# A change to a kernel

A Trainium2 kernel in Tile for eight cores. Each change is traced through the code before it is run; then its result is given, and at the end why.

## The reference

~~~python
import numpy as np
import jax
import jax.numpy as jnp
def _softmax(x, axis=-1):
    return jax.nn.softmax(x, axis=axis)
def _gelu(x):
    return jax.nn.gelu(x, approximate=True)
def _silu(x):
    return jax.nn.silu(x)
def _sigmoid(x):
    return jax.nn.sigmoid(x)
def _layernorm(x, axis=-1, eps=1e-05):
    m = jnp.mean(x, axis=axis, keepdims=True)
    v = jnp.var(x, axis=axis, keepdims=True)
    return (x - m) / jnp.sqrt(v + eps)
def _scatter_add(tgt, idx, src, axis=0):
    return tgt.at[idx].add(src)
def _segment_sum(src, seg, n):
    return jax.ops.segment_sum(src, seg, n)
kernel_name = 'mk_sandwich_d1_jaxref_r8_aa481d'
def setup_float32(seed: int=0):
    np.random.seed(seed)
    _w = jnp.asarray
    def _L0_attn_setup():
        import jax, jax.numpy as jnp
        import numpy as np
        B, N, C = (2, 256, 128)
        H = 16
        D = C // H
        key = jax.random.key(0)
        ks = jax.random.split(key, 5)
        s = 0.02
        return {'x': jax.random.normal(ks[0], (B, N, C), dtype=jnp.float32), 'qkv_w': jax.random.normal(ks[1], (C, 3 * C), dtype=jnp.float32) * s, 'qkv_b': jax.random.normal(ks[2], (3 * C,), dtype=jnp.float32) * s, 'proj_w': jax.random.normal(ks[3], (C, C), dtype=jnp.float32) * s, 'proj_b': jax.random.normal(ks[4], (C,), dtype=jnp.float32) * s}
    _L0_attn_in = _L0_attn_setup()
    def _L0_ffn_setup():
        import jax, jax.numpy as jnp
        import numpy as np
        D_IN, D_HID = (128, 512)
        def _ternary(key, shape):
            return jax.random.randint(key, shape, -1, 2).astype(jnp.float32)
        def _tlin(x, w, s):
            return jnp.einsum('bsi,oi->bso', x, w) * s
        key = jax.random.key(0)
        ks = jax.random.split(key, 12)
        inv = lambda fan: 1.0 / np.sqrt(fan).astype(np.float32)
        return {'x': jax.random.normal(ks[0], (4, 256, D_IN), dtype=jnp.float32), 'w1_w': _ternary(ks[1], (D_HID, D_IN)), 'w1_s': jax.random.uniform(ks[2], (D_HID,), dtype=jnp.float32) * inv(D_IN), 'w2_w': _ternary(ks[3], (D_HID, D_IN)), 'w2_s': jax.random.uniform(ks[4], (D_HID,), dtype=jnp.float32) * inv(D_IN), 'h1_w': _ternary(ks[5], (D_HID, D_HID)), 'h1_s': jax.random.uniform(ks[6], (D_HID,), dtype=jnp.float32) * inv(D_HID), 'h2_w': _ternary(ks[7], (D_HID, D_HID)), 'h2_s': jax.random.uniform(ks[8], (D_HID,), dtype=jnp.float32) * inv(D_HID), 'w3_w': _ternary(ks[9], (D_IN, D_HID)), 'w3_s': jax.random.uniform(ks[10], (D_IN,), dtype=jnp.float32) * inv(D_HID)}
    _L0_ffn_in = _L0_ffn_setup()
    _d = {'L0_attn_x': _L0_attn_in['x'], 'L0_attn_qkv_w': _L0_attn_in['qkv_w'], 'L0_attn_qkv_b': _L0_attn_in['qkv_b'], 'L0_attn_proj_w': _L0_attn_in['proj_w'], 'L0_attn_proj_b': _L0_attn_in['proj_b'], 'L0_ffn_w1_w': _L0_ffn_in['w1_w'], 'L0_ffn_w1_s': _L0_ffn_in['w1_s'], 'L0_ffn_w2_w': _L0_ffn_in['w2_w'], 'L0_ffn_w2_s': _L0_ffn_in['w2_s'], 'L0_ffn_h1_w': _L0_ffn_in['h1_w'], 'L0_ffn_h1_s': _L0_ffn_in['h1_s'], 'L0_ffn_h2_w': _L0_ffn_in['h2_w'], 'L0_ffn_h2_s': _L0_ffn_in['h2_s'], 'L0_ffn_w3_w': _L0_ffn_in['w3_w'], 'L0_ffn_w3_s': _L0_ffn_in['w3_s']}
    _x0 = _d['L0_attn_x']
    _d['L0_attn_x'] = jax.random.normal(jax.random.fold_in(jax.random.key(0), 1), (16, 512, 128), dtype=_x0.dtype)
    del _x0
    return _d
def reference_float32(L0_attn_x, L0_attn_qkv_w, L0_attn_qkv_b, L0_attn_proj_w, L0_attn_proj_b, L0_ffn_w1_w, L0_ffn_w1_s, L0_ffn_w2_w, L0_ffn_w2_s, L0_ffn_h1_w, L0_ffn_h1_s, L0_ffn_h2_w, L0_ffn_h2_s, L0_ffn_w3_w, L0_ffn_w3_s):
    def _L0_attn_ref(x, qkv_w, qkv_b, proj_w, proj_b):
        import jax, jax.numpy as jnp
        import numpy as np
        B, N, C = (2, 256, 128)
        H = 16
        D = C // H
        b, n, c = x.shape
        scale = (c // H) ** (-0.5)
        qkv = x @ qkv_w + qkv_b
        qkv = qkv.reshape(b, n, 3, H, D)
        q, k, v = jnp.moveaxis(qkv, 2, 0)
        attn = jnp.einsum('bnhd,bmhd->bhnm', q, k) * scale
        attn = jax.nn.softmax(attn, axis=-1)
        out = jnp.einsum('bhnm,bmhd->bnhd', attn, v).reshape(b, n, c)
        out = out @ proj_w + proj_b
        return out
    def _L0_ffn_ref(x, w1_w, w1_s, w2_w, w2_s, h1_w, h1_s, h2_w, h2_s, w3_w, w3_s):
        import jax, jax.numpy as jnp
        import numpy as np
        D_IN, D_HID = (128, 512)
        def _ternary(key, shape):
            return jax.random.randint(key, shape, -1, 2).astype(jnp.float32)
        def _tlin(x, w, s):
            return jnp.einsum('bsi,oi->bso', x, w) * s
        h = jax.nn.silu(_tlin(x, w1_w, w1_s)) * _tlin(x, w2_w, w2_s)
        h = jax.nn.gelu(_tlin(h, h1_w, h1_s), approximate=False)
        h = jax.nn.gelu(_tlin(h, h2_w, h2_s), approximate=False)
        return _tlin(h, w3_w, w3_s)
    x = L0_attn_x
    x = x + _layernorm(_L0_attn_ref(_layernorm(x, axis=-1), L0_attn_qkv_w, L0_attn_qkv_b, L0_attn_proj_w, L0_attn_proj_b), axis=-1)
    x = x + _layernorm(_L0_ffn_ref(_layernorm(x, axis=-1), L0_ffn_w1_w, L0_ffn_w1_s, L0_ffn_w2_w, L0_ffn_w2_s, L0_ffn_h1_w, L0_ffn_h1_s, L0_ffn_h2_w, L0_ffn_h2_s, L0_ffn_w3_w, L0_ffn_w3_s), axis=-1)
    return x
_drawn_inputs = setup_float32
def setup_float32(seed=0):
    import zlib
    import numpy as np
    out = dict(_drawn_inputs(seed))
    spreads = {}
    factors = {}
    for name, (base, spread) in spreads.items():
        noise = np.random.default_rng([zlib.crc32(name.encode()), seed]).standard_normal(out[name].shape)
        drawn = base * np.exp(spread * noise) if base else spread * noise
        out[name] = jnp.asarray(drawn.astype(out[name].dtype))
    for name, factor in factors.items():
        out[name] = (out[name] * factor).astype(out[name].dtype)
    return out
def setup_inputs():
    return {k: jnp.asarray(v).astype(jnp.bfloat16) for k, v in setup_float32(0).items()}
def reference(**inputs):
    out = reference_float32(**{k: v.astype(jnp.float32) for k, v in inputs.items()})
    return jax.tree.map(lambda v: v.astype(jnp.bfloat16), out)
~~~

## The kernel

This version passes the check below. Parts that the changes do not touch are left out, as marked.

~~~python
import numpy as np
import concourse.bass as bass
import concourse.tile as tile
from concourse import mybir
from concourse.libnrt import PhysicalAddress
from concourse.replica_groups import get_cc_xor_peer_info
from concourse.libnrt import get_dma_mask_from_physical, logical_to_physical_core_id
from concourse.masks import make_identity
F32 = mybir.dt.float32
BF = mybir.dt.bfloat16
I32 = mybir.dt.int32
AF = mybir.ActivationFunctionType
OP = mybir.AluOpType
ET = mybir.EngineType
AX = mybir.AxisListType
P = 128
C = 128
H = 16
D = 8
EPS = 1e-5
SCALE = float(D) ** -0.5
SAFE = 70.0
UNITS = ((0, 0, (0, 1)), (0, 1, (0, 1)), (1, 0, (0, 1)), (1, 1, (0,)), (1, 1, (1,)))
RANK = (
    32.09, 0.01, 33.9, 32.25, 8.27, 110.1, 2.58, 34.81, 57.52, 5.46, 115.72, 98.29, 33.25, 70.14, 36.62, 42, 72.89, 76.83, 15.5, 51.39, 8.8, 24.33,
    46.87, 26.29, 58.54, 15.24, 46.59, 4.38, 334.19, 54.99, 28.4, 41.5, 43.76, 7.67, 9.31, 16.06, 27.67, 28.16, 0.55, 35.24, 51.42, 14.3, 0, 283.31,
    50.09, 33.88, 27.2, 24.34, 32.5, 279.65, 15.61, 31.78, 63.12, 62.69, 27.02, 30.53, 392.84, 0, 41.2, 1.81, 38.5, 28.05, 347.47, 44.49, 42.04,
    41.93, 39.45, 74.06, 34.35, 322.52, 43.06, 8.74, 49.06, 59.72, 109.83, 98, 2.56, 105.3, 90.28, 104.15, 61.17, 330.36, 8.71, 83.25, 0, 70.51,
    31.34, 51.36, 30.42, 422.65, 60.41, 5.43, 62.09, 18.04, 49.89, 13.11, 2.76, 35.86, 25.35, 283.3, 40.55, 29.76, 25.84, 25.24, 65.18, 54.94, 24.88,
    26.59, 33.78, 21.84, 37.33, 119.94, 46.55, 9.66, 3.12, 10.55, 48.53, 98.21, 8.67, 51.03, 19.48, 41.73, 48.8, 34.12, 145.14, 4.7, 0.14, 9.38, 1.81,
    30.19, 63.01, 62.75, 42.96, 28.78, 45.71, 6.61, 39, 56.86, 52.88, 32.31, 0, 30.62, 6.88, 37.95, 65.21, 20.68, 45.87, 35, 7.2, 4.14, 28.7, 76.8,
    8.46, 278.92, 39.54, 44.04, 19.52, 68.91, 0, 120.18, 10.03, 58.18, 35.92, 282.79, 47.35, 22.8, 44.97, 38.72, 7.3, 10.92, 41.77, 29.78, 112.43,
    16.18, 34.33, 16.86, 53.6, 328.95, 14.44, 94.61, 45.38, 27.07, 0.1, 79.57, 62.65, 30.62, 11.4, 22.94, 30.62, 3.37, 38.44, 25.84, 47.15, 58.28,
    10.11, 28.51, 18.07, 56.82, 26.44, 48.34, 11.43, 1.87, 13.54, 37.97, 58.59, 1.23, 25.53, 392.93, 92.43, 38.59, 13.49, 30.88, 17.37, 20.58, 95.56,
    4.63, 9.91, 53.36, 29.18, 54.31, 84.32, 37.17, 32.53, 4.22, 40.25, 51.63, 90.89, 13.47, 85.29, 43.5, 47.45, 38.02, 37.68, 65.78, 55.59, 3.58,
    34.54, 33.01, 288.96, 4.7, 5.38, 36.95, 21.96, 1.57, 0.38, 8.9, 45.49, 46.02, 32.37, 13.01, 34.79, 30.18, 8.79, 36.59, 17.66, 42.23, 21.07, 39.61,
    21.85, 40.06, 41.3, 47.43, 48.92, 45.78, 87.88, 76.84, 69.58, 105.68, 35.47, 84.03, 11.45, 50.92, 58.09, 23.44, 6.97, 43.16, 20.15, 91.16, 72.34,
    42.79, 383.66, 5.62, 50.41, 43.92, 47.96, 32.66, 38.64, 45.35, 22.02, 24.31, 328.88, 13.7, 19.08, 108.2, 3.05, 71.27, 9.99, 30.75, 277.78, 105.6,
    25.44, 58.02, 50.33, 49.44, 0, 15.69, 26.18, 92.14, 60.59, 3.85, 28.91, 119.85, 39.43, 98.21, 35.94, 92.73, 21.04, 39.52, 127.77, 49.13, 14.92,
    31.42, 37.6, 11.7, 27.33, 279.88, 34.38, 337.41, 17.67, 52.79, 86.5, 58.08, 22, 37.78, 18.92, 81.09, 60.37, 39.69, 65.15, 3.61, 85.42, 40.54,
    43.01, 65.56, 14.13, 23.56, 1.11, 59.09, 93.31, 32.76, 16.06, 3.22, 13.16, 58.58, 14.87, 24.18, 58.59, 32.38, 13.61, 4.71, 14.37, 23.45, 6.72,
    25.52, 145.14, 13.65, 37.33, 102.03, 45.22, 71.24, 59.75, 30.67, 36.5, 32.56, 22.88, 122.34, 43.92, 32.33, 85.16, 25.25, 15.37, 53.62, 88.03,
    6.68, 4.58, 16.37, 14.71, 26.75, 42.51, 14.17, 33.11, 16.78, 35.85, 87.17, 30.99, 51.35, 48.49, 52.52, 37.13, 56.27, 16.3, 51.96, 47.44, 7.74,
    49.11, 24.07, 22.83, 4.94, 15.25, 43.24, 24.46, 18.55, 45.91, 4.41, 18.66, 27.79, 23.85, 18.78, 21.34, 2.86, 39.55, 118.88, 76.63, 38.57, 21.46,
    415.66, 97.01, 28.84, 399.53, 35.14, 2.2, 279.78, 28.92, 59.53, 49.47, 61.44, 60.19, 0, 39.32, 78.16, 39.28, 28.93, 51, 394.57, 34.14, 8.45,
    15.52, 335.66, 6.52, 18.64, 4.9, 0, 87.84, 43.85,
)
NCREF = []
class Op:
    def __init__(self, eng, dur, fn, deps=(), prio=50, cols=0, need=None, frees=(), mode=0):
        self.mode = mode
        self.eng = eng if isinstance(eng, tuple) else (eng,)
        self.dur, self.fn, self.prio, self.need = dur, fn, prio, need
        self.cols, self.weight = cols if isinstance(cols, tuple) else (cols, cols)
        self.deps = [d for d in deps if d is not None]
        self.frees = list(frees)
        self.banks = ()
        self.table = None
class Planner:
    HOP = {
        "ACT": {"PE": 197, "DVE": 155, "POOL": 80, "SP": 200, "ACT": 0},
        "DVE": {"PE": 197, "ACT": 142, "POOL": 70, "SP": 200, "DVE": 60},
        "PE": {"DVE": 149, "ACT": 190, "POOL": 80, "SP": 1700, "PE": 0},
        "POOL": {"PE": 197, "DVE": 155, "ACT": 180, "SP": 200, "POOL": 0},
        "SP": {"PE": 200, "DVE": 200, "ACT": 200, "POOL": 200, "SP": 0},
    }
    TICKS = {3: 3500, 4: 1500}
    def __init__(self):
        self.ops = []
        self.last = None
    def add(self, *a, **k):
        op = Op(*a, **k)
        op.id = len(self.ops)
        self.ops.append(op)
        return op
    def plan(self, t0, prio):
        free = dict(t0)
        avail = [t0["PE"]] * 8
        ticks = dict(self.TICKS)
        mode = 0
        table = "exp"
        n = len(self.ops)
        end = [None] * n
        banks = [()] * n
        wait = [len(o.deps) for o in self.ops]
        users = [[] for _ in range(n)]
        for o in self.ops:
            for d in o.deps:
                users[d.id].append(o)
        pending = {}
        def admit(o):
            e = o.eng[0]
            hop = self.HOP[e]
            r = 0
            for d in o.deps:
                r = max(r, end[d.id] + hop[d.eng[0]])
            pending[o.id] = (r, o)
        for o in self.ops:
            if not wait[o.id]:
                admit(o)
        order = []
        while pending:
            tail = self.last is not None and end[self.last.id] is not None
            cand = {}
            got = {}
            for r, o in pending.values():
# ... lines 107 to 110 left out
                if o.need:
# ... lines 112 to 116 left out
                    for b in bk:
                        if avail[b] > start:
                            start = avail[b]
                cand.setdefault(o.eng[0], []).append((start, prio[o.id], o.id, o))
            pick = None
            for c in cand.values():
                first = min(c)[0]
                x = min((y for y in c if y[0] <= first + 120), key=lambda y: (y[1], y[0], y[2]))
                limit = x[0] + (x[3].dur + x[3].cols * 0.7) * 0.6
                soon = [y for y in c if y[1] < x[1] - 5 and y[0] < limit]
                if soon:
                    x = min(soon, key=lambda y: (y[1], y[0], y[2]))
                if pick is None or x[0] < pick[0]:
                    pick = x
            if pick is None:
                return None
            start, _, k, o = pick
            del pending[k]
            if o.need:
                banks[k] = got[o.need]
                for b in banks[k]:
                    avail[b] = None
            dur = o.dur
            e = o.eng[0]
            if o.table and o.table != table:
                table = o.table
                dur += 1283
            if e == "PE":
                t = int(start // 3413.333)
                if o.mode != mode:
                    mode = o.mode
                    if start - free["PE"] < 108:
                        dur += 108 - (start - free["PE"])
                strm = o.cols * ((0.513 if ticks.get(t - 2, 0) >= 3060 else 0.417) if ticks.get(t - 1, 0) >= 3060 else 0.833)
                dur += strm
                strm = strm or dur
                for q in range(t, int((start + dur) // 3413.333) + 1):
                    part = min(start + dur, (q + 1) * 3413.333) - max(start + dur - strm, q * 3413.333)
                    if part > 0:
                        ticks[q] = ticks.get(q, 0) + o.weight * part / strm
            end[k] = start + dur
            for x in o.eng:
                free[x] = end[k]
            for f, which in o.frees:
                for b in ([banks[f.id][which]] if which is not None else banks[f.id]):
                    avail[b] = end[k] + self.HOP["PE"][e]
            order.append(o)
            for u in users[k]:
                wait[u.id] -= 1
                if not wait[u.id]:
                    admit(u)
        if len(order) < n:
            return None
        return end, order, banks
    def run(self, t0, prio=None):
        end, order, banks = self.plan(t0, prio or [o.prio for o in self.ops])
        for o in order:
            o.banks = banks[o.id]
        for o in order:
            n0 = NCREF[0].get_next_instruction_name()
            o.fn(*([o.banks] if o.need else []))
            print("MAP", o.id, n0, NCREF[0].get_next_instruction_name(), end[o.id], flush=True)
    @staticmethod
    def pick(need, avail, tail):
        if need == "pair2":
            ks = sorted((k for k in range(3) if avail[2 * k] is not None and avail[2 * k + 1] is not None),
                        key=lambda k: max(avail[2 * k], avail[2 * k + 1]))
            if len(ks) < 2:
                return None
            return (2 * ks[0], 2 * ks[0] + 1, 2 * ks[1], 2 * ks[1] + 1)
        kind, n = need
        pool = (6, 7) if kind == "m" and not tail else range(8)
        bs = sorted((b for b in pool if avail[b] is not None), key=lambda b: avail[b])
        if kind == "m" and tail and len(bs) < 4:
            return None
        return tuple(bs[:n]) if len(bs) >= n else None
def input_shard_spec():
    return {"L0_attn_x": (("core_a", "core_b", "hbm"), None, None)}
def kernel(tc, ins, outs):
    nc = tc.nc
    NCREF.append(nc)
    x_in = ins["L0_attn_x"]
    out = outs[0]
    import contextlib
    es = contextlib.ExitStack()
    with es:
        cst = es.enter_context(tc.sbuf_pool(name="cst", bufs=1))
        wk = es.enter_context(tc.sbuf_pool(name="wk", bufs=3))
        sm = es.enter_context(tc.sbuf_pool(name="sm", bufs=6))
        ptp = es.enter_context(tc.sbuf_pool(name="ptp", bufs=10))
        psum = es.enter_context(tc.psum_pool(name="psum", bufs=1))
        pair = [psum.tile([P, 2, 512], F32, name=f"pair{k}", offset=4096 * k) for k in range(3)]
        early = [psum.tile([P, 512], F32, name=f"early{k}", offset=8192 + 2048 * k) for k in range(2)]
        solo = [psum.tile([P, 512], F32, name=f"solo{k}", offset=2048 * k) for k in range(8)]
        def bank(b, shape=None, dt=F32):
            v = early[b - 8][:] if b >= 8 else solo[b][:]
            if dt == BF:
                v = v.bitcast(BF)
            if shape is None:
                return v[:, 0:512]
            size = 1
            for d in shape:
                size *= d
            names = "abc"[:len(shape)]
            return v[:, 0:size].rearrange(f"p ({' '.join(names)}) -> p {' '.join(names)}", **dict(zip(names[1:], shape[1:])))
        es.enter_context(tc.manual_schedule(engines={ET.Activation, ET.PE, ET.DVE, ET.Pool}))
        x_sb = [cst.tile([P, 2, 2, C], BF, name=f"x{b}") for b in range(2)]
        wqkv = cst.tile([P, 384], BF, name="wqkv")
        brow0 = cst.tile([1, 384], BF, name="brow0")
        bvB = cst.tile([P, 128], BF, name="bvB")
        pbB = cst.tile([P, 128], BF, name="pbB")
        projw = cst.tile([P, 128], BF, name="projw")
        qkvb = ins["L0_attn_qkv_b"]
        nc.sync.dma_start(out=x_sb[0][:], in_=x_in[0, :, :].rearrange("(u p t) c -> p u t c", u=2, t=2))
        nc.scalar.dma_start(out=wqkv[:], in_=ins["L0_attn_qkv_w"][:, :])
        nc.sync.dma_start(out=brow0[:], in_=qkvb[:].unsqueeze(0))
        nc.sync.dma_start(out=x_sb[1][:], in_=x_in[1, :, :].rearrange("(u p t) c -> p u t c", u=2, t=2))
        nc.sync.dma_start(out=bvB[:], in_=qkvb[256:384].unsqueeze(0).broadcast_to([P, 128]))
        nc.sync.dma_start(out=pbB[:], in_=ins["L0_attn_proj_b"][:].unsqueeze(0).broadcast_to([P, 128]))
        wnat = {}
        snat = {}
        for nm, o, i in (("w1", 512, 128), ("w2", 512, 128), ("h1", 512, 512), ("h2", 512, 512), ("w3", 128, 512)):
            oc = o // P
            wnat[nm] = cst.tile([P, oc, i], BF, name=f"wn_{nm}")
            snat[nm] = cst.tile([P, oc], BF, name=f"sn_{nm}")
            nc.sync.dma_start(out=wnat[nm][:], in_=ins[f"L0_ffn_{nm}_w"][:, :].rearrange("(p oc) i -> p oc i", oc=oc))
            nc.sync.dma_start(out=snat[nm][:], in_=ins[f"L0_ffn_{nm}_s"][:].rearrange("(p oc) -> p oc", oc=oc))
            if nm == "w2":
                nc.sync.dma_start(out=projw[:], in_=ins["L0_attn_proj_w"][:, :])
        ident = cst.tile([P, P], BF, name="ident")
        make_identity(nc, ident[:])
        nhalf = cst.tile([P, 4], F32, name="nhalf")
        nc.gpsimd.memset(nhalf[:], -0.5)
        rest = cst.tile([P, P], BF, name="rest")
        nc.vector.memset(rest[:], 0.0)
        def spin(n, dst=None):
            for _ in range(n):
                nc.tensor.matmul(pair[0][:, 0, 0:P] if dst is None else dst[:, 0:P], lhsT=rest[:], rhs=rest[:], start=True, stop=True)
        one1 = cst.tile([1, 1], BF, name="one1")
        nc.vector.memset(one1[:], 1.0)
        one_row = cst.tile([1, P], BF, name="one_row")
        nc.vector.memset(one_row[:], 1.0)
        epsc = cst.tile([P, 1], F32, name="epsc")
        nc.vector.memset(epsc[:], EPS)
        warm = cst.tile([1, 1], F32, name="warm")
        nc.scalar.activation(warm[:], one1[:], AF.Sqrt)
        onec = cst.tile([P, 1], BF, name="onec")
        nc.vector.memset(onec[:], 1.0)
        wqk = cst.tile([P, 2, 4, P], BF, name="wqk")
        nc.vector.memset(wqk[:], 0.0)
        brow = cst.tile([1, 2, 4, P], BF, name="brow")
        nc.vector.memset(brow[:], 0.0)
        nc.vector.memset(brow[:, 1, :, :].rearrange("p j (i e) -> p (j i) e", i=4)[:, :, D:D + 1], 1.0)
        negmax = [cst.tile([P, 4, 512], BF, name=f"negmax{b}") for b in range(2)]
        vaug = [cst.tile([P, 4, H, 32], BF, name=f"vaug{b}") for b in range(2)]
        nc.gpsimd.memset(negmax[0][:].rearrange("p j q -> p (j q)").bitcast(F32), 0.0)
        serial = [0]
        class Norm:
            def __init__(self, n):
                serial[0] += 1
                k = serial[0]
                self.n = n
                self.st = cst.tile([P, n, 6], F32, name=f"st{k}")
                self.mv = cst.tile([P, n, 2], F32, name=f"mv{k}")
                self.ve = cst.tile([P, n, 1], F32, name=f"ve{k}")
                self.r = cst.tile([P, n, 1], F32, name=f"rs{k}")
            def stats(self, srcs):
                for k, v in enumerate(srcs):
                    nc.vector.bn_stats(self.st[:, k, :], v)
                for k in range(self.n):
                    nc.vector.bn_aggr(self.mv[:, k, :], self.st[:, k, :])
            def rstd(self):
                nc.gpsimd.tensor_scalar(self.ve[:], self.mv[:, :, 1:2], EPS, None, op0=OP.add)
                nc.gpsimd.tensor_tensor(self.r[:], self.ve[:], nhalf[:, 0:self.n].unsqueeze(2), op=OP.pow)
            def root(self):
                nc.scalar.activation(self.ve[:], self.mv[:, :, 1:2], AF.Sqrt, bias=epsc[:])
            def invert(self):
                nc.vector.reciprocal(self.r[:], self.ve[:])
            def mean(self, t):
                return self.mv[:, t, 0:1]
            def rs(self, t):
                return self.r[:, t, :]
        xn = [cst.tile([P, 4, C], BF, name=f"xn{b}") for b in range(2)]
        norm0 = [(Norm(2), Norm(2)), Norm(4)]
        def ln_stats(b):
            norm0[b].stats([x_sb[b][:, u, t, :] for u in range(2) for t in range(2)])
        def ln_apply(b):
            for k in range(4):
                nc.vector.tensor_scalar(xn[b][:, k, :], x_sb[b][:, k // 2, k % 2, :], norm0[b].mean(k), norm0[b].rs(k), op0=OP.subtract, op1=OP.mult)
        def ln0_apply(h, ts=(0, 1)):
            for t in ts:
                nc.vector.tensor_scalar(xn[0][:, 2 * h + t, :], x_sb[0][:, h, t, :], norm0[0][h].mean(t), norm0[0][h].rs(t), op0=OP.subtract, op1=OP.mult)
        for h in range(2):
            norm0[0][h].stats([x_sb[0][:, h, t, :] for t in range(2)])
        wsq = cst.tile([P, 256], BF, name="wsq")
        nc.scalar.activation(wsq[:], wqkv[:, 0:256], AF.Square)
        bsq = cst.tile([1, 256], BF, name="bsq")
        nc.scalar.activation(bsq[:], brow0[:, 0:256], AF.Square)
        def fill_wqk(s):
            nc.scalar.copy(
                wqk[:, s, :, :].rearrange("p j (i e) -> p j i e", i=4)[:, :, :, 0:D],
                wqkv[:, s * 128:(s + 1) * 128].rearrange("p (j i e) -> p j i e", j=4, i=4),
            )
        def fill_brow(s):
            nc.gpsimd.tensor_copy(
                brow[:, s, :, :].rearrange("p j (i e) -> p j i e", i=4)[:, :, :, 0:D],
                brow0[:, s * 128:(s + 1) * 128].rearrange("p (j i e) -> p j i e", j=4, i=4),
            )
        norm0[0][0].root()
        fill_wqk(0)
        fill_wqk(1)
        norm0[0][1].root()
        nc.scalar.activation(warm[:], one1[:], AF.Exp)
        fill_brow(0)
        fill_brow(1)
        nc.gpsimd.memset(vaug[0][:].rearrange("p k h e -> p (k h e)").bitcast(F32), 0.0)
        nc.gpsimd.memset(vaug[0][:, :, :, D:D + 1], 1.0)
        spin(27)
        cps = bank(8)[0:1, 0:256]
        nc.tensor.matmul(cps, lhsT=onec[:], rhs=wsq[:], start=True, stop=False)
        nc.tensor.matmul(cps, lhsT=one1[:], rhs=bsq[:], start=False, stop=True)
        hn = cst.tile([1, 32], F32, name="hn")
        norm0[0][0].invert()
        ln0_apply(0)
        nc.vector.tensor_reduce(hn[:], cps.rearrange("p (g e) -> p g e", e=D), axis=AX.X, op=OP.add)
        hp = cst.tile([1, 16], F32, name="hp")
        nc.vector.tensor_tensor(hp[:], hn[:, 0:16], hn[:, 16:32], op=OP.mult)
        hm = cst.tile([1, 1], F32, name="hm")
        flag = cst.tile([1, 1], I32, name="flag")
        limit = (SAFE / (129.0 * SCALE)) ** 2
        bcol = cst.tile([P, 10], F32, name="bcol")
        bps = bank(7)[:, 0:10]
        qT = [[cst.tile([P, 512], BF, name=f"qT{b}{j}") for j in range(4)] for b in range(2)]
        kT = [[cst.tile([P, 512], BF, name=f"kT{b}{j}") for j in range(4)] for b in range(2)]
        xnTs = [cst.tile([P, 512], BF, name=f"xnT{b}") for b in range(2)]
        ALL = slice(0, 512)
        def turn_x(b, bk, ks=range(4)):
            tp = bank(bk, dt=BF)
            for k in ks:
                nc.tensor.transpose(tp[:, k * P:(k + 1) * P], xn[b][:, k, :], ident[:])
        def turn_x_evac(b, bk, sl=ALL):
            nc.vector.tensor_copy(xnTs[b][:, sl], bank(bk, dt=BF)[:, sl])
        def qk_mm(b, j, which, bk, sl=ALL):
            nc.tensor.matmul(bank(bk)[:, sl], lhsT=wqk[:, which, j, :], rhs=xnTs[b][:, sl], start=True, stop=True)
        def qk_evac(b, j, which, bk, act=False, slow=False, sl=ALL):
            bias = bcol[:, which * 4 + j:which * 4 + j + 1]
            dst = (qT, kT)[which][b][j]
            if act:
                nc.scalar.activation(dst[:, sl], bank(bk)[:, sl], AF.Identity, bias=bias)
            elif which == 0 and not slow:
                nc.vector.scalar_tensor_tensor(dst[:, sl], bank(bk)[:, sl], bias, negmax[b][:, j, sl], op0=OP.add, op1=OP.add)
            else:
                nc.vector.tensor_scalar(dst[:, sl], bank(bk)[:, sl], bias, None, op0=OP.add)
        dense = [cst.tile([P, 512], BF, name=f"dense{w}") for w in range(2)]
        def dense_mm(w, bk):
            nc.tensor.matmul(bank(bk), lhsT=wqkv[:, w * 128:(w + 1) * 128], rhs=xnTs[1][:], start=True, stop=True)
        def dense_evac(w, bk):
            nc.vector.tensor_scalar(dense[w][:], bank(bk), bcol[:, 8 + w:9 + w], None, op0=OP.add)
        def spread(j, w):
            for i in range(4):
                r = (4 * j + i) * D
                nc.sync.dma_start(out=(qT, kT)[w][1][j][32 * i:32 * i + D, :], in_=dense[w][r:r + D, :])
        ones_pair = float(np.array([0x3F803F80], dtype=np.uint32).view(np.float32)[0])
        def blank(w):
            for j in range(4):
                nc.gpsimd.memset((qT, kT)[w][1][j][:].bitcast(F32), ones_pair if w else 0.0)
        def v_mm(b, bk):
            for k in range(4):
                nc.tensor.matmul(bank(bk)[:, k * P:(k + 1) * P], lhsT=xnTs[b][:, k * P:(k + 1) * P], rhs=wqkv[:, 256:384], start=True, stop=True)
        def v_evac(b, bk):
            nc.vector.tensor_tensor(
                vaug[b][:, :, :, 0:D], bank(bk, (4, H, D)),
                bvB[:].rearrange("p (h e) -> p h e", e=D).unsqueeze(1).broadcast_to([P, 4, H, D]), op=OP.add)
        def row_max(b):
            with tc.If(unsafe):
                if b == 0:
                    ln0_apply(1, (1,))
                turn_x(b, 6)
                turn_x_evac(b, 6)
                for j in range(4):
                    for w in range(2):
                        qk_mm(b, j, w, 6 + w)
                        qk_evac(b, j, w, 6 + w, slow=True)
                mx = wk.tile([P, 4, 4, 4], F32, name="mx")
                for j in range(4):
                    for t in range(4):
                        for i in range(4):
                            ps = bank(6 + i % 2)
                            nc.tensor.matmul(ps, lhsT=qT[b][j][32 * i:32 * i + 32, t * P:(t + 1) * P],
                                             rhs=kT[b][j][32 * i:32 * i + 32, :], start=True, stop=True, tile_position=(32 * i, 0))
                            nc.vector.reduce_max(mx[:, t, j, i:i + 1], ps, axis=AX.X)
                for j in range(4):
                    mp = wk.tile([P, 4, P], BF, name="mp")
                    nc.vector.memset(mp[:], 0.0)
                    nc.vector.tensor_scalar(mp[:].rearrange("p t (i e) -> p t i e", i=4)[:, :, :, D], mx[:, :, j, :], -1.0, None, op0=OP.mult)
                    tp = bank(6 + j % 2, dt=BF)
                    for t in range(4):
                        nc.tensor.transpose(tp[:, t * P:(t + 1) * P], mp[:, t, :], ident[:])
                    nc.vector.tensor_copy(negmax[b][:, j, :], tp)
                for j in range(4):
                    qk_mm(b, j, 0, 6 + j % 2)
                    qk_evac(b, j, 0, 6 + j % 2)
        wT = {}
        wS = {}
        for nm in wnat:
            oc, i = wnat[nm].shape[1], wnat[nm].shape[2]
            wS[nm] = (cst.tile([P, oc, i], BF, name=f"ws_{nm}"), cst.tile([P, oc], F32, name=f"sf_{nm}"))
            wT[nm] = cst.tile([P, i // P, oc, P], BF, name=f"wT_{nm}")
        def scale_weight(nm, a, lo, hi):
            ws, sf = wS[nm]
            if a == 0 and lo == 0:
                nc.gpsimd.tensor_scalar(sf[:], snat[nm][:], 0.5 if nm == "w2" else 1.0, None, op0=OP.mult)
            nc.gpsimd.tensor_scalar(ws[:, a, lo:hi], wnat[nm][:, a, lo:hi], sf[:, a:a + 1], None, op0=OP.mult)
        def turn_weight(nm, g, bk):
            ws = wS[nm][0]
            oc, i = ws.shape[1], ws.shape[2]
            ic = i // P
            for n, (k, a) in enumerate([(k, a) for k in range(ic) for a in range(oc)][g * 8:g * 8 + 8]):
                src = ws[:, a, :].rearrange("p (m c) -> p c m", c=ic)[:, k, :] if ic > 1 else ws[:, a, :]
                nc.tensor.transpose(bank(bk, (8, P), BF)[:, n, :], src, ident[:])
        def turn_weight_evac(nm, g, bk):
            flat = wT[nm][:].rearrange("p k a o -> p (k a o)")
            n = min(8, flat.shape[1] // P)
            nc.vector.tensor_copy(flat[:, g * 8 * P:(g * 8 + n) * P], bank(bk, (n * P,), BF))
        NU = len(UNITS)
        nq = [P * len(ts) for _, _, ts in UNITS]
        po = {}
        groups = []
        for u in range(NU):
            nk = 512 // nq[u]
            for j in range(4):
                for k in range(0, 4, nk):
                    groups.append((u, j, list(range(k, k + nk))))
        pts = {}
        def scores(g, bks):
            u, j, ks = groups[g]
            b, qh, ts = UNITS[u]
            q0 = qh * 256 + ts[0] * P
            n = nq[u]
            for x, kt in enumerate(ks):
                for i in range(4):
                    nc.tensor.matmul(pair[bks[i] // 2][:, bks[i] % 2, :].rearrange("p (k q) -> p k q", q=n)[:, x, :], lhsT=kT[b][j][32 * i:32 * i + 32, kt * P:(kt + 1) * P],
                                     rhs=qT[b][j][32 * i:32 * i + 32, q0:q0 + n],
                                     start=True, stop=True, tile_position=(32 * i, 0))
        def expo(g, c, bks):
            u, j, ks = groups[g]
            pt = ptp.tile([P, 2, len(ks), nq[u]], BF, name="pt")
            nc.scalar.activation(pt[:].rearrange("p h k q -> p h (k q)"), pair[bks[2 * c] // 2][:], AF.Exp, scale=SCALE)
            pts[g, c] = pt
        def units(nm, shape, dt=BF):
            return [cst.tile([P] + shape(len(UNITS[u][2])), dt, name=f"{nm}{u}") for u in range(NU)]
        o_sb = units("o_sb", lambda n: [n, H, D])
        oT = units("oT", lambda n: [n * P])
# ... lines 470 to 486 left out
        def nt(u):
            return range(len(UNITS[u][2]))
        def av(u, j, gs, bk):
            b, qh, ts = UNITS[u]
            po = bank(bk, (len(ts), 4, D + 1))
            begin = True
            for g in gs:
                for i in range(4):
                    for x, kt in enumerate(groups[g][2]):
                        for t in nt(u):
                            nc.tensor.matmul(po[:, t, i, :], lhsT=pts[g, i // 2][:, i % 2, x, t * P:(t + 1) * P],
                                             rhs=vaug[b][:, kt, 4 * j + i, 0:D + 1],
                                             start=begin, stop=(kt == 3), skip_group_check=True)
                            begin = False
        def av_evac(u, j, bk):
            n = len(nt(u))
            po = bank(bk, (n, 4, D + 1))
            rc = rec[u][:, :, 4 * j:4 * j + 4, :]
            nc.vector.reciprocal(rc, po[:, :, :, D:D + 1])
            nc.vector.tensor_tensor(o_sb[u][:, :, 4 * j:4 * j + 4, :], po[:, :, :, 0:D], rc.broadcast_to([P, n, 4, D]), op=OP.mult)
        def avt(u, j, gs, bk):
            b = UNITS[u][0]
            for g in gs:
                for x, kt in enumerate(groups[g][2]):
                    for i in range(4):
                        nc.tensor.matmul(bank(bk)[32 * i:32 * i + 32, 0:nq[u]], lhsT=vaug[b][:, kt, 4 * j + i, :], rhs=pts[g, i // 2][:, i % 2, x, :],
                                         start=(kt == 0), stop=(kt == 3), skip_group_check=True, tile_position=(0, 32 * i))
        def avt_evac(u, j, bk):
            nc.vector.tensor_copy(oU[u][:, j, :], bank(bk)[:, 0:nq[u]])
        def turn_o(u, bk):
            tp = bank(bk, (len(nt(u)), 4, P), BF)
            for t in nt(u):
                for j in range(4):
                    nc.tensor.transpose(tp[:, t, j, :], oU[u][:, j, t * P:(t + 1) * P], ident[:])
        def turn_o_evac(u, bk):
            n = len(nt(u))
            tp = bank(bk, (n, H, 32), BF)
            nc.vector.reciprocal(rec[u][:], tp[:, :, :, D:D + 1])
            nc.vector.tensor_tensor(o_sb[u][:], tp[:, :, :, 0:D], rec[u][:].broadcast_to([P, n, H, D]), op=OP.mult)
        def xpart(u):
            b, qh, ts = UNITS[u]
            return x_sb[b][:, qh, ts[0]:ts[-1] + 1, :]
        def proj_bias(u, bk):
            for t in nt(u):
                nc.tensor.matmul(bank(bk)[:, t * P:(t + 1) * P], lhsT=one_row[:], rhs=pbB[0:1, :], start=(t == 0), stop=False, skip_group_check=True)
        def proj(u, bk, direct):
            for t in nt(u):
                nc.tensor.matmul(bank(bk)[:, t * P:(t + 1) * P], lhsT=oT[u][:, t * P:(t + 1) * P], rhs=projw[:], start=not direct, stop=True, skip_group_check=direct)
        def resid(u, nm, src):
            for t in nt(u):
                nc.vector.scalar_tensor_tensor(x1[u][:, t, :], src(t), nm.rs(t), xpart(u)[:, t, :], op0=OP.mult, op1=OP.add)
        def recenter(u, nm):
            for t in nt(u):
                nc.vector.tensor_tensor(mr[u][:, t, :], nm.mean(t), nm.rs(t), op=OP.mult)
                nc.vector.tensor_scalar(x1[u][:, t, :], x1[u][:, t, :], mr[u][:, t, :], None, op0=OP.subtract)
        def nshift(u, nm):
            nc.gpsimd.tensor_tensor(mr[u][:], nm.mv[:, :, 0:1], nm.r[:], op=OP.mult)
            nc.gpsimd.tensor_scalar(mr[u][:], mr[u][:], -1.0, None, op0=OP.mult)
        def out_shift(u, nm):
            nm.rstd()
            nc.gpsimd.tensor_tensor(nm.ve[:], nm.mv[:, :, 0:1], nm.r[:], op=OP.mult)
            nc.gpsimd.tensor_tensor(nm.ve[:], mr[u][:], nm.ve[:], op=OP.subtract)
        def out_scale(u, nm, bk):
            for t in nt(u):
                nc.scalar.activation(y[u][:, t, :], bank(bk)[:, t * P:(t + 1) * P], AF.Identity, bias=nm.ve[:, t, :], scale=nm.rs(t))
        def out_add(u):
            nc.gpsimd.tensor_tensor(yo[u][:], y[u][:], x1[u][:], op=OP.add)
        def apply2(u, nm):
            for t in nt(u):
                nc.vector.tensor_scalar(xn2[u][:, t, :], x1[u][:, t, :], nm.mean(t), nm.rs(t), op0=OP.subtract, op1=OP.mult)
        def turn2(u, src, bk):
            for t in nt(u):
                nc.tensor.transpose(bank(bk, dt=BF)[:, t * P:(t + 1) * P], src(t), ident[:])
        def turn2_evac(u, dst, bk):
            nc.vector.tensor_copy(dst[:], bank(bk, dt=BF)[:, 0:nq[u]])
        HALF = (slice(0, 2), slice(2, 4))
        def half(u, bk):
            return bank(bk, (2, nq[u]))
        def layer_in(w, u, h, bk):
            for o in range(2):
                nc.tensor.matmul(half(u, bk)[:, o, :], lhsT=wT[w][:, 0, 2 * h + o, :], rhs=xn2T[u][:], start=True, stop=True)
        def layer_h(w, src, u, h, os_, is_, bk):
            for o in os_:
                for i in is_:
                    nc.tensor.matmul(half(u, bk)[:, o, :], lhsT=wT[w][:, i, 2 * h + o, :], rhs=src[u][:, i, :],
                                     start=(i == 0 and o == 0), stop=(i == 3), skip_group_check=True)
        def out_mm(u, bk):
            for t in nt(u):
                for i in range(4):
                    nc.tensor.matmul(bank(bk)[:, t * P:(t + 1) * P], lhsT=h2[u][:, i, t * P:(t + 1) * P], rhs=wT["w3"][:, i, 0, :], start=(i == 0), stop=(i == 3))
        def out_center(u, nm, bk):
            for t in nt(u):
                nc.vector.tensor_scalar(y[u][:, t, :], bank(bk)[:, t * P:(t + 1) * P], nm.mean(t), None, op0=OP.subtract)
        def out_final(u, nm):
            for t in nt(u):
                nc.vector.scalar_tensor_tensor(yo[u][:, t, :], y[u][:, t, :], nm.rs(t), x1[u][:, t, :], op0=OP.mult, op1=OP.add)
        slots = []
        for u in range(NU):
            if UNITS[u][:2] not in slots:
                slots.append(UNITS[u][:2])
        gath = [cst.tile([P, 8, 2, C], BF, name=f"gath{s}") for s in range(len(slots))]
        def part(u, r):
            ts = UNITS[u][2]
            return gath[slots.index(UNITS[u][:2])][:, r, ts[0]:ts[-1] + 1, :]
        out_v = out.rearrange("(r b) (q p t) c -> p r b q t c", b=2, q=2, t=2)
        cch = []
        def open_cc():
            cch.append(es.enter_context(tc.collective(replica_groups=[list(range(8))], shared_outs=[g[:] for g in gath], sems=NU)))
        def send(us_):
            cc = cch[0]
# ... lines 597 to 619 left out
        LO, HI = slice(0, 256), slice(256, 512)
        spin(4)
        turn_x(0, 6, (0, 1))
        spin(3)
        for s in range(2):
            for j in range(4):
                nc.tensor.matmul(bps[:, s * 4 + j:s * 4 + j + 1], lhsT=brow[:, s, j, :], rhs=one1[:], start=True, stop=True)
        for w in range(2):
            nc.tensor.matmul(bps[:, 8 + w:9 + w], lhsT=brow0[:, w * 128:(w + 1) * 128], rhs=one1[:], start=True, stop=True)
        turn_x_evac(0, 6, LO)
        nc.vector.reduce_max(hm[:], hp[:], axis=AX.X)
        nc.vector.tensor_scalar(flag[:], hm[:], limit, None, op0=OP.is_gt)
        norm0[0][1].invert()
        nc.vector.tensor_copy(bcol[:], bps)
        ln0_apply(1, (0,))
        qk_mm(0, 0, 0, 9, LO)
        qk_mm(0, 0, 1, 8, LO)
        qk_evac(0, 0, 1, 8, act=True, sl=LO)
        qk_evac(0, 0, 0, 9, sl=LO)
        spin(6)
        unsafe = nc.values_load(flag[0:1, 0:1], engines=[ET.PE, ET.DVE], min_val=0, max_val=1)
        turn_x(0, 6, (2,))
        row_max(0)
        pl = Planner()
        n = len(groups)
        def evac(src, dur, fn, prio, eng="DVE", deps=(), which=None):
            k = 0 if which is None else which
            return pl.add(eng, dur, lambda: fn(src.banks[k]), [src] + list(deps), prio, frees=[(src, which)])
        ready = {}
        vready = {}
        def plan_qk(b, j, w, dep, prio):
            m = pl.add("PE", 0, lambda bks: qk_mm(b, j, w, bks[0]), dep, prio, cols=512, need=("m", 1))
            ready.setdefault((b, j), []).append(evac(m, 660, lambda bk: qk_evac(b, j, w, bk), prio))
        def plan_v(b, dep, prio):
            m = pl.add("PE", 0, lambda bks: v_mm(b, bks[0]), dep, prio, cols=512, need=("m", 1))
            vready[b] = evac(m, 602, lambda bk: v_evac(b, bk), prio)
        ready[0, 0] = []
        la0 = pl.add("DVE", 223, lambda: ln0_apply(1, (1,)), (), 0)
        tx0 = pl.add("PE", 0, lambda bks: turn_x(0, bks[0], (3,)), [la0], 0.02, cols=128, need=("m", 1))
        tx0 = evac(tx0, 200, lambda bk: turn_x_evac(0, bk, HI), 0)
        half0 = {}
# ... lines 661 to 672 left out
        def aug1():
            nc.gpsimd.memset(vaug[1][:].rearrange("p k h e -> p (k h e)").bitcast(F32), 0.0)
            nc.gpsimd.memset(vaug[1][:, :, :, D:D + 1], 1.0)
        va1 = pl.add("POOL", 1300, aug1, (), 1.2)
        nm1 = [pl.add("POOL", 964, lambda w=w: blank(w), (), 1 + 0.1 * w) for w in range(2)]
        def arm1(bks):
            row_max(1)
        rm1 = pl.add(("PE", "DVE"), 700, arm1, [ap1] + nm1, 5, need=("m", 2))
        rm1.frees = [(rm1, None)]
        tx1 = pl.add("PE", 0, lambda bks: turn_x(1, bks[0]), [rm1], 5, cols=512, need=("m", 1))
        tx1e = evac(tx1, 331, lambda bk: turn_x_evac(1, bk), 5)
        plan_v(1, [tx1e, va1], 6.9)
        dn = []
        for w in range(2):
            m = pl.add("PE", 0, lambda bks, w=w: dense_mm(w, bks[0]), [tx1e], 6 + w, cols=512, need=("m", 1))
            dn.append(evac(m, 660, lambda bk, w=w: dense_evac(w, bk), 6 + w))
        for j in range(4):
            ready[1, j] = [pl.add("SP", 2240, lambda j=j, w=w: spread(j, w), [dn[w], nm1[w]], j) for w in range(2)]
        scaled = {}
        wready = {}
        def plan_weight(nm, prio, step):
            i = wnat[nm].shape[2]
            ops = []
            for a in range(wnat[nm].shape[1]):
                for lo in range(0, i, step):
                    ops.append(pl.add("POOL", 254 + 2.5 * step + (0 if a or lo else 283), lambda a=a, lo=lo: scale_weight(nm, a, lo, lo + step), ops[:1] + [arrive[nm]], prio))
            wready[nm] = []
            count = wnat[nm].shape[1] * i // P
            for g in range((count + 7) // 8):
                n = min(8, count)
                t = pl.add("PE", 0, lambda bks, g=g: turn_weight(nm, g, bks[0]), ops, prio, cols=128 * n, need=("m", 1))
                wready[nm].append(evac(t, 62 + 67 * n, lambda bk, g=g: turn_weight_evac(nm, g, bk), prio))
        arrive = {}
        for nm, dur in (("w1", 50), ("w2", 760), ("h1", 2300), ("h2", 1600), ("w3", 470)):
# ... lines 707 to 713 left out
        S = {}
        E = {}
        A = {}
        V = {}
        for g in range(n):
# ... lines 719 to 722 left out
            for c in range(2):
                prev = E[g][0] if c else (E[g - 1][1] if g else None)
                e = pl.add("ACT", 904, lambda g=g, c=c: expo(g, c, S[g].banks), [S[g], prev, V.get(g - 5)], 1)
                e.frees = [(S[g], 2 * c), (S[g], 2 * c + 1)]
                E[g].append(e)
            if g + 1 == n or groups[g + 1][:2] != (u, j):
                gs = [k for k in range(n) if groups[k][:2] == (u, j)]
# ... lines 730 to 745 left out
        def plan_unit(u):
# ... lines 747 to 756 left out
            if late:
                p0 = pl.add("PE", 0, lambda bks: proj_bias(u, bks[0]), [A[u, 0], last], 2.5, cols=(128 * k, 0), need=(kind, 1))
                p = pl.add("PE", 0, lambda: proj(u, p0.banks[0], True), [t, p0], q, cols=128 * k)
            else:
                p = pl.add("PE", 0, lambda bks: proj(u, bks[0], False), [t], q, cols=128 * k, need=(kind, 1))
# ... lines 762 to 784 left out
            if late:
                for h, sl in enumerate(HALF):
                    m = pl.add("PE", 0, lambda bks, h=h: layer_in("w1", u, h, bks[0]), [xt] + wready["w1"], q, cols=256 * k, need=("late", 1))
                    tt = pl.add("ACT", 50 + 214 * k, lambda m=m, sl=sl: nc.scalar.activation(th[u][:, sl, :], half(u, m.banks[0]), AF.Tanh, scale=0.5), [m], 0)
                    half_us.append(evac(m, 65 + 268 * k, lambda bk, sl=sl: nc.vector.scalar_tensor_tensor(
                        us[u][:, sl, :], th[u][:, sl, :], 1.0, half(u, bk), op0=OP.add, op1=OP.mult), q, deps=[tt]))
            else:
                es_ = []
                for h, sl in enumerate(HALF):
                    m = pl.add("PE", 0, lambda bks, h=h: layer_in("w1", u, h, bks[0]), [xt] + wready["w1"], q - 0.5, cols=256 * k, need=("m", 1))
                    es_.append(evac(m, 65 + 268 * k, lambda bk, sl=sl: nc.vector.tensor_copy(a_sb[u][:, sl, :], half(u, bk)), q - 0.5))
                tt = pl.add("ACT", 95 + 427 * k, lambda: nc.scalar.activation(th[u][:], a_sb[u][:], AF.Tanh, scale=0.5), es_, 0)
                gt = pl.add("DVE", 65 + 535 * k, lambda: nc.vector.scalar_tensor_tensor(us[u][:], th[u][:], 1.0, a_sb[u][:], op0=OP.add, op1=OP.mult), [tt], q)
                half_us = [gt, gt]
            gs = []
            for h, sl in enumerate(HALF):
                m = pl.add("PE", 0, lambda bks, h=h: layer_in("w2", u, h, bks[0]), ([xt] if late else half_us) + wready["w2"], q, cols=256 * k, need=(kind, 1))
                gs.append(evac(m, 65 + 268 * k, lambda bk, sl=sl: nc.vector.tensor_tensor(gT[u][:, sl, :], half(u, bk), us[u][:, sl, :], op=OP.mult), q, deps=[half_us[h]]))
            def direct(w, src, dst, sdeps, pr):
                a = [pl.add("PE", 0, lambda bks, h=h: layer_h(w, src, u, h, range(2), range(2), bks[0]), [sdeps[0], last] + wready[w], pr + 0.01 * h, cols=512 * k, need=("late", 1)) for h in range(2)]
                outs_ = []
                for h, sl in enumerate(HALF):
                    m = pl.add("PE", 0, lambda h=h: layer_h(w, src, u, h, range(2), range(2, 4), a[h].banks[0]), [a[h]] + sdeps, pr - 0.02 + 0.01 * h, cols=512 * k)
                    e = pl.add("ACT", 50 + 214 * k, lambda h=h, sl=sl: nc.scalar.activation(dst[u][:, sl, :], half(u, a[h].banks[0]), AF.Gelu), [m, a[h]], pr)
                    e.table = "gelu"
                    e.frees = [(a[h], None)]
                    outs_.append(e)
                return outs_
            if u < z - 2:
                es_ = []
                for h, sl in enumerate(HALF):
# ... lines 816 to 822 left out
                    e.frees = [(a, None)]
                    es_.append(e)
                ge = pl.add("ACT", 95 + 427 * k, lambda: nc.scalar.activation(h1[u][:], hp1[u][:], AF.Gelu), es_ + [last], 15 + u)
                ge.table = "gelu"
# ... lines 827 to 847 left out
~~~

## The check

Each version is built for the chip and then run in the instruction-level simulator with its race detector on. The run must end, and the outputs must be finite and agree with the reference within bounds. A version can fail by a data race, a semaphore race, a deadlock, NaN or inf, wrong values, a read of memory that it has not written, or a refusal by the build. The simulator fills memory that was never written with NaN and refuses most reads of bytes that still belong to an earlier tile. Tile gives a tile its slot at its first write; tiles of one tag take their slots in the order in which the code first writes them, while other ready work may be reordered; a deadlock over slots is found when the kernel is built.

## Change 1, to the kernel above

~~~diff
--- before.py
+++ after.py
@@ -45,7 +45,6 @@
     415.66, 97.01, 28.84, 399.53, 35.14, 2.2, 279.78, 28.92, 59.53, 49.47, 61.44, 60.19, 0, 39.32, 78.16, 39.28, 28.93, 51, 394.57, 34.14, 8.45,
     15.52, 335.66, 6.52, 18.64, 4.9, 0, 87.84, 43.85,
 )
-NCREF = []
 class Op:
     def __init__(self, eng, dur, fn, deps=(), prio=50, cols=0, need=None, frees=(), mode=0):
         self.mode = mode
@@ -173,9 +172,7 @@
         for o in order:
             o.banks = banks[o.id]
         for o in order:
-            n0 = NCREF[0].get_next_instruction_name()
             o.fn(*([o.banks] if o.need else []))
-            print("MAP", o.id, n0, NCREF[0].get_next_instruction_name(), end[o.id], flush=True)
     @staticmethod
     def pick(need, avail, tail):
         if need == "pair2":
@@ -194,7 +191,6 @@
     return {"L0_attn_x": (("core_a", "core_b", "hbm"), None, None)}
 def kernel(tc, ins, outs):
     nc = tc.nc
-    NCREF.append(nc)
     x_in = ins["L0_attn_x"]
     out = outs[0]
     import contextlib
@@ -343,7 +339,7 @@
         nc.vector.tensor_tensor(hp[:], hn[:, 0:16], hn[:, 16:32], op=OP.mult)
         hm = cst.tile([1, 1], F32, name="hm")
         flag = cst.tile([1, 1], I32, name="flag")
-        limit = (SAFE / (129.0 * SCALE)) ** 2
+        limit = -1.0
         bcol = cst.tile([P, 10], F32, name="bcol")
         bps = bank(7)[:, 0:10]
         qT = [[cst.tile([P, 512], BF, name=f"qT{b}{j}") for j in range(4)] for b in range(2)]
~~~

### Trace

1. The diff, hunk by hunk.
 - `NCREF = []` is removed: a Python list only.
 - In `Planner.run`, `n0 = ...` and `print("MAP", ...)` go. No instruction, buffer or semaphore is touched.
 - `NCREF.append(nc)` is removed.
 - `limit` goes from `(SAFE / (129.0 * SCALE)) ** 2` to `-1.0`. It feeds `flag`, then `unsafe`, then the `tc.If(unsafe)` in `row_max`. The code under it touches banks 6 and 7, `xn[0]`, `xnTs`, `qT`, `kT`, `mx`, `mp` and `negmax`.

2. Is any removed name still used? `NCREF` appeared in three places and all three go. `end` is still unpacked from `self.plan(...)`, where the unpacking needs it. `get_next_instruction_name` fed only the print. These hunks close.

3. What does the flag become? `hp` is the product of two sums of squares, so each entry is at least 0 and `hm` is at least 0. `nc.vector.tensor_scalar(flag[:], hm[:], limit, None, op0=OP.is_gt)` asks hm > -1.0, which is true, so `flag` = 1. That lies inside `min_val=0, max_val=1`. Both `row_max(0)` and `row_max(1)` now execute.

4. Does an engine without the register run inside the If? `values_load` covers PE and DVE. The body issues `tensor_scalar`, `transpose`, `tensor_copy`, `matmul`, `reduce_max` and `memset` on `nc.vector` and `nc.tensor`; `qk_evac(..., slow=True)` and the last `qk_evac` both avoid the `act` branch. Only PE and DVE appear.

5. Do row tiles collide in a PSUM bank? In the `mx` loop, i=0 (row tile 0) goes to bank 6, i=1 to bank 7, i=2 (row tile 64) to bank 6 again. The Trainium skill's PSUM page says different row tiles must not write one bank at once. Between i=0 and i=2 stands `reduce_max` reading bank 6: it waits for the first matmul, and the second waits for it. At t=0, i=3 and t=1, i=1 the same holds for bank 7. This closes through the read.

6. Is the row maximum itself right? `mp` places -max at column 32i+8; the transpose makes it row 32i+8 of `negmax[b][:, j, :]`. `brow[:, 1, ...]` puts 1.0 at that row of kT, so the score loses its maximum. For b=1, `negmax[1]` is never memset, but the first evacuation is `slow` and the copy writes all of it before the last `qk_evac`. `spread` later rewrites only rows 32i..32i+7, leaving row 8. `mp` with j=3 reuses j=0's slot after its transposes. All close.

7. Does anything outside the If rely on banks 6 or 7 across it? Just before `row_max(0)` comes `turn_x(0, 6, (2,))`: it writes bf16 columns 256:384 of bank 6, bytes 512..767 per partition. No evacuation stands between it and `row_max(0)`. After the If, `tx0` does `turn_x(0, bks[0], (3,))`, only columns 384:512, and then `turn_x_evac(0, bk, HI)`, with HI = `slice(256, 512)`. The evacuation therefore reads k=2 data left in bank 6 from before the If. `pick` for ("m", 1) sorts (6, 7) by equal `avail`, so 6 comes first if nothing took it earlier; the passing version also needs 6 here, and the plan does not depend on `limit`.

8. What does bank 6 hold after the body? First trip: `turn_x(0, 6)` rewrites k=0..3, harmless. Then `qk_mm(0, j, 0, 6)` for j=0..3, the i=0 and i=2 scores, the `mp` transposes for j=0 and 2, and last `qk_mm(0, 2, 0, 6)` with `ALL`: 512 fp32, all 2048 bytes. Bytes 512..767 are now fp32 columns 128..191 of that product.

9. What does the evacuation give? `xnTs[0][:, 256:384]` was right inside the If, but is overwritten with halves of fp32 words. Odd columns get the high half, a plausible bf16; even columns get the low 16 mantissa bits read as bf16. `wqk` leaves 32 nonzero output rows (4 heads x 8), so 32 x 64 = 2048 near-random patterns arise. An exponent of all ones occurs about once in 256, giving roughly 8 inf/NaN, and many others are near 1e30 or above.

10. Where do they go? `v_mm(0, ...)` reads all four 128-column blocks of `xnTs[0]`, and the keys of that range need it too. A NaN in any contracted feature makes that token's whole V row NaN. All 512 keys enter every softmax row, so batch 0 is spoiled.

11. Weighing: the If body is sound on its own and PE/DVE dependencies order it, so no race is found. The stale k=2 block in bank 6 is certain on every schedule and holds written bytes, so it is no unwritten read. Wild bit patterns make NaN or inf the expected first symptom, ahead of merely wrong finite values.

Verdict before the run: it produces NaN or inf (chance of passing: 4 in 100).

### Result

The version produced NaN or inf.

~~~text
concourse.bass_interp.WorkerFailure: Worker process crashed during simulation: 1 (exit code 1), 2 (exit code 1), 3 (exit code 1), 4 (exit code 1), 5 (exit code 1), 6 (exit code 1), 7 (exit code 1), 8 (exit code 1)
Worker 1 raised bass_rust.NonfiniteError: solo6_120 has 8 nan elements, 0.0244140625%
(The other workers' errors are in this exception's `raised`, and on stderr.)
~~~

## Trying a fix

Steps 7 to 9 found it. `solo6_120` is bank 6; 8 elements at 0.0244140625% make 32768, which is 128 partitions by the 256 columns of `HI`. A repair must write block k=2 after the conditional body; moving `turn_x(0, 6, (2,))` leaves the plan untouched.

~~~diff
--- before.py
+++ after.py
@@ -635,6 +635,6 @@
         spin(6)
         unsafe = nc.values_load(flag[0:1, 0:1], engines=[ET.PE, ET.DVE], min_val=0, max_val=1)
+        row_max(0)
         turn_x(0, 6, (2,))
-        row_max(0)
         pl = Planner()
         n = len(groups)
~~~

The transpose of block k=2 now follows the last use of bank 6 in the body, and `xn[0]` block 2 is ready from `ln0_apply(1, (0,))`. No tile, bank or planned operation changes. `row_max(1)` asks for both banks, so no open block crosses it. The remaining risk is a second fault in the newly executed body, such as a wrong value for batch 1 that the NaN hid; its traced layout looks sound. Chance of passing: 88 in 100.

The patched version passed the check.

The run confirms the move: the check passed with both bodies executed, though the patched version was not run on a chip. It cures the fault and keeps all of change 1. "A repair must write block k=2 after the conditional body" is too strong: evacuating columns 256:384 before the branch would also save the block, provided that the evacuation after `tx0` were narrowed from `HI` to columns 384:512, since otherwise it would copy the overwritten bytes over them.

## Why change 1 failed

The rule comes from the code: the bytes of a bank that a conditional body overwrites may carry no data across the branch, unless that data is written again before its later reader.

The kernel before the change has the same lines; there the flag stays 0. `limit` is about 2.36, and weights of spread 0.02 give a product near 0.17.

On a chip the same overwrite would feed garbage into `xnTs[0]`, so the harm is real (not run).

The trace in hindsight. The forecast was right. Steps 7 and 8 decided it, and they hold. Step 9's estimate recounts: 32 rows by 64 even columns is 2048, and one pattern in 256 gives about 8, as reported. Step 10 was not reached, since the simulator stopped at the `solo6` operand. Step 7's choice of bank 6 for `tx0` rested partly on left-out scheduling lines; the tile name in the message settles it. The pass of the patched version supports step 11's view that the body is otherwise sound.

To carry over. When a change makes a rarely taken conditional body run, list every PSUM bank it writes and check whether any data placed there before the branch is read after it.
